# A change to a kernel

A Trainium2 kernel in raw Bass. Each change is traced through the code before it is run; then its result is given, and at the end why.

## The inputs

From the reference program:

~~~python
kernel_name = 'mk_conv_seq_d4_conv_nhwc512_r4_fe2bd6'
~~~

The reference program's inputs, by name, type and shape:

~~~text
x: float32 [8, 16, 16, 128]
L0_conv_Wq: float32 [128, 16]
L0_conv_bq: float32 [16]
L0_conv_Wk: float32 [128, 16]
L0_conv_bk: float32 [16]
L0_conv_Wv: float32 [128, 128]
L0_conv_bv: float32 [128]
L0_conv_gamma: float32 [1]
L1_conv_w1: float32 [2, 8, 16, 16]
L1_conv_b1: float32 [2, 8, 16]
L1_conv_w2: float32 [2, 8, 16, 16]
L1_conv_b2: float32 [2, 8, 16]
L2_conv_Wq: float32 [128, 16]
L2_conv_bq: float32 [16]
L2_conv_Wk: float32 [128, 16]
L2_conv_bk: float32 [16]
L2_conv_Wv: float32 [128, 128]
L2_conv_bv: float32 [128]
L2_conv_gamma: float32 [1]
L3_conv_gn_gamma: float32 [128]
L3_conv_gn_beta: float32 [128]
L3_conv_wq: float32 [128, 128]
L3_conv_bq: float32 [128]
L3_conv_wk: float32 [128, 128]
L3_conv_bk: float32 [128]
L3_conv_wv: float32 [128, 128]
L3_conv_bv: float32 [128]
L3_conv_wo: float32 [128, 128]
L3_conv_bo: float32 [128]
~~~

## The kernel

This version passes the check below. Parts that the changes do not touch are left out, as marked.

~~~python
from collections import namedtuple
from contextlib import ExitStack
import numpy as np
import concourse.bass as bass
from concourse import mybir
BATCH, HEIGHT, WIDTH, C = 8, 16, 16, 128
TOKENS = HEIGHT * WIDTH
TILE = 128
TILES = TOKENS // TILE
LAYERS = 4
MIXER, NORMED = 1, 3
CQ = C // 8
CV = C + 1
BLOCKS, BS = 8, 16
GROUPS = 32
SHRINK = 0.01
WARM_UP = 3
EPS = 1e-6
SCALE3 = 1.0 / float(np.sqrt(np.float32(C)))
FMAX = 3.0e38
ROWS = [[0, 8, 1, 2, 3, 13, 14, 15], [4, 5, 6, 7, 9, 10, 11, 12]]
XT_LOADS = [(0, 1), (1, 2), (2, 4), (4, BATCH)]
X_LOADS = [(0, 2), (2, BATCH)]
FIXED = 4
HALF = (TILE // 2 + FIXED // 2, TILE // 2)
SUMS = sum(HALF)
FREQ = 2 * SUMS
# ... lines 28 to 46 left out
    def cas(a, n):
        t = 2.0 * np.pi * ((a % n) / n)
        return np.cos(t) + np.sin(t)
# ... lines 50 to 67 left out
CONSTANTS = ["cas", "forward", "backward", "mask", "half_average"]
CONSTANT_WIDTHS = [C, FREQ, TILES * TILE, C, C]
Job = namedtuple("Job", "layer image")
JOBS = [Job(layer, image) for layer in range(LAYERS) for image in range(BATCH)]
DRAIN = 3
def job_at(slot, back):
    return JOBS[slot - back] if 0 <= slot - back < len(JOBS) else None
def attends(job):
    return job is not None and job.layer != MIXER
def mixes(job):
    return job is not None and job.layer == MIXER
def scales(job):
    return attends(job) and job.layer > MIXER
def nth(job):
    before = job.layer - (job.layer > MIXER)
    return (0 if mixes(job) else before * BATCH) + job.image + 1
PREPARED = {1: "weights2", 2: "weights3", 3: "values3", 4: "bias3",
            5: "mixer0", 6: "mixer1", 7: "mixer2", 8: "mixer3"}
WHEN = {name: k + 1 for k, name in enumerate(PREPARED.values())}
PAIR = 2
def completed_pair(job):
    if job is None or job.layer != NORMED - 1 or job.image % PAIR != PAIR - 1:
        return None
    return job.image // PAIR
SMALL_AT = {0: 0, 2: 3 * C + 1}
SMALL_WIDTH = 2 * (3 * C + 1)
COLUMNS = ["b1k", "b1n", "b2k", "b2n", "gn_gamma", "gn_beta", "bq3", "bv3",
           "gamma0", "gamma2"]
def build(nc, x_rows_d, x_t_d, ident_columns_d, constants_d, small_d, values0_d, values_d,
          blocks_d, layer3_d, out):
    fp32 = mybir.dt.float32
    ALU = mybir.AluOpType
    ACT = mybir.ActivationFunctionType
    ctx = ExitStack()
    with ctx:
        def sb(name, shape):
            return ctx.enter_context(nc.sbuf_tensor(name, shape, fp32))
        def sem(name):
            return ctx.enter_context(nc.semaphore(name))
        ident_columns = sb("ident_columns", [C, C + len(COLUMNS)])
        ident = ident_columns[:, 0:C]
        column = {n: ident_columns[:, C + k:C + k + 1] for k, n in enumerate(COLUMNS)}
        constants = sb("constants", [C, sum(CONSTANT_WIDTHS)])
        at, views = 0, {}
        for name, width in zip(CONSTANTS, CONSTANT_WIDTHS):
            views[name] = constants[:, at:at + width]
            at += width
        small = sb("small", [CQ, SMALL_WIDTH])
        values0 = sb("values0", [C, 2 * C])
        values = sb("values", [C, 3 * C])
        blocks = sb("blocks", [C, 2, 3, BS])
        layer3 = sb("layer3", [C, 4 * C + 1])
        uw = {n: sb(f"uw{n}", [C, C + 1]) for n in (0, 2, 3)}
        vw = {n: sb(f"vw{n}", [C, CV]) for n in (0, 2, 3)}
        vb = {n: sb(f"vb{n}", [C, CV]) for n in (0, 2, 3)}
        bq3_rows = sb("bq3_rows", [C, C])
# ... lines 124 to 139 left out
        negated = sb("negated", [TILE, 2, TILES, TOKENS])
        lowest = sb("lowest", [TILE, 2, TILES])
# ... lines 142 to 167 left out
        banks = ctx.enter_context(nc.psum_tensor("banks", [128, 8, 512], fp32))
        def half(job):
            return job.image % 2
        def energy_bank(job):
            return banks[:, half(job), :]
        u_bank, z_bank = banks[:, 2, 0:TOKENS], banks[:, 2, 0:FREQ]
        value_bank, w_bank = banks[:, 3, 0:TILES * CV], banks[:, 3, 0:FREQ]
        mixed_bank, g_bank = banks[:, 4, 0:TOKENS], banks[:, 4, 0:TOKENS]
        probs_t_bank, y_bank = banks[:, 5, :], banks[:, 5, 0:TOKENS]
        back_bank = banks[:, 6, 0:TOKENS]
        turned_bank = banks[:, 7, 0:TOKENS]
        prepared_bank = banks[:, 7, 0:C + 3]
        mean_bank, variance_bank = banks[:, 7, 0:PAIR], banks[:, 7, PAIR:2 * PAIR]
        ident_loaded = sem("ident_loaded")
        small_loaded = sem("small_loaded")
        values0_loaded = sem("values0_loaded")
        values_loaded = sem("values_loaded")
        blocks_loaded = sem("blocks_loaded")
# ... lines 186 to 188 left out
        x_loaded = [sem(f"x_loaded{k}") for k in range(len(X_LOADS))]
        stored = sem("stored")
        warm_up_ready = sem("warm_up_ready")
        weights0_psum = sem("weights0_psum")
        prepared_psum = sem("prepared_psum")
        weights_ready = {n: sem(f"weights_ready{n}") for n in (0, 2, 3)}
        rows3_ready = sem("rows3_ready")
        halves_made = sem("halves_made")
        diagonal_ready = sem("diagonal_ready")
        mixer_ready = sem("mixer_ready")
        pool_constants = sem("pool_constants")
        u_psum, u_ready = sem("u_psum"), sem("u_ready")
        v_psum, v_ready = sem("v_psum"), sem("v_ready")
        energy_psum, negated_ready = sem("energy_psum"), sem("negated_ready")
# ... lines 203 to 206 left out
        layer_done = {n: sem(f"layer_done{n}") for n in range(LAYERS)}
        z_psum, z_ready = sem("z_psum"), sem("z_ready")
# ... lines 209 to 213 left out
        turned_psum, turned_ready = sem("turned_psum"), sem("turned_ready")
        stats_ready, mean_sum_ready = sem("stats_ready"), sem("mean_sum_ready")
        group_mean_psum, group_mean_ready = sem("group_mean_psum"), sem("group_mean_ready")
        spread_steps, spread_ready = sem("spread_steps"), sem("spread_ready")
        variance_psum, group_var_ready = sem("variance_psum"), sem("group_var_ready")
        scale_steps, normed_ready = sem("scale_steps"), sem("normed_ready")
        def channels_first(job):
            if job.layer == 0:
                return xt_in[:, job.image, :]
            if job.layer == NORMED:
                return normed[:, job.image % 4, :]
            return stream[:, job.image, :]
        def wait_channels_first(engine, job):
            if job.layer == 0:
                engine.wait_ge(xt_loaded[[e > job.image for _, e in XT_LOADS].index(True)], 16)
            elif job.layer == NORMED:
                engine.wait_ge(normed_ready, job.image + 1)
            else:
                engine.wait_ge(layer_done[MIXER], job.image + 1)
# ... lines 233 to 235 left out
        def flat(t):
            return t.rearrange("p t k -> p (t k)")
        def halves(columns):
            return columns.rearrange("p (a b) -> p a b", a=2)
        block = ctx.enter_context(nc.Block())
        def load_xt(engine, k):
            begin, end = XT_LOADS[k]
            engine.dma_start(flat(xt_in[:, begin:end]),
                             x_t_d[:, begin * TOKENS:end * TOKENS]).then_inc(xt_loaded[k], 16)
        def load_x(engine, k):
            begin, end = X_LOADS[k]
            at = TILES * C
            engine.dma_start(rows[:, begin:end].rearrange("p b t c -> p (b t c)"),
                             x_rows_d[:, begin * at:end * at]).then_inc(x_loaded[k], 16)
        def store(engine, i, at, tokens):
            engine.dma_start(out[:, i, at:at + tokens],
                             stream[:, i, at:at + tokens]).then_inc(stored, 16)
        @block.sync
        def _(sp):
            sp.dma_start(small[:, :], small_d).then_inc(small_loaded, 16)
            for k in range(len(XT_LOADS)):
                load_xt(sp, k)
            sp.dma_start(blocks[:, :, :, :], blocks_d).then_inc(blocks_loaded, 16)
            sp.dma_start(constants[:, :], constants_d).then_inc(constants_loaded, 16)
            for i in range(BATCH - 1):
                sp.wait_ge(layer_done[NORMED], i + 1)
                store(sp, i, 0, TOKENS)
            sp.wait_ge(layer_done[NORMED], BATCH)
            store(sp, BATCH - 1, 0, TILE)
            sp.wait_ge(stored, (BATCH + 1) * 16)
# ... lines 266 to 346 left out
            def slot(now):
                ahead, back1 = job_at(now, -1), job_at(now, 1)
                spread_pair, scale_pair = (completed_pair(job_at(now, k)) for k in (5, 6))
                if spread_pair is not None:
                    channel_spreads(spread_pair)
                if scale_pair is not None:
                    norm_scales(scale_pair)
                if ahead is not None and ahead.layer == NORMED:
                    normalize(ahead)
                if scales(back1):
                    scale_probs(back1)
# ... lines 358 to 364 left out
        def _(pe):
            def small_products(b, wq_t, bk_wk_t, bq, bq_rows):
                bk, wk_t = bk_wk_t[:, 0:1], bk_wk_t[:, 1:C + 1]
                nc.tensor.matmul(b[:, 0:C + 1], wq_t, bk_wk_t, start=True, stop=True)
                nc.tensor.matmul(b[:, C + 1:C + 2], wk_t, bq, start=True, stop=True)
                return nc.tensor.matmul(b[:, C + 2:C + 3], bq_rows, bk, start=True, stop=True)
            def plain_products(n, b):
                parts = small[:, SMALL_AT[n]:SMALL_AT[n] + SMALL_WIDTH // 2]
                return small_products(b, parts[:, 0:C], parts[:, C:2 * C + 1],
                                      parts[:, 2 * C + 1:2 * C + 2], parts[:, 2 * C + 1:3 * C + 1])
            def prepare(name):
                b = prepared_bank
                wv_t, wo = layer3[:, 2 * C + 1:3 * C + 1], layer3[:, 3 * C + 1:4 * C + 1]
                cas = views["cas"]
                a2, a2_t, b2_t = diagonal[:, 0, 1], diagonal[:, 0, 2], diagonal[:, 1, 2]
                if name == "weights2":
                    pe.wait_ge(weights_ready[0], 3)
                    mm = plain_products(2, b)
                elif name == "weights3":
                    pe.wait_ge(weights_ready[2], 3)
                    pe.wait_ge(layer3_loaded, 16)
                    pe.wait_ge(ident_loaded, 16)
                    pe.wait_ge(rows3_ready, 2)
                    mm = small_products(b, layer3[:, 0:C], layer3[:, C:2 * C + 1], column["bq3"],
                                        bq3_rows[:, :])
                elif name == "values3":
                    pe.wait_ge(weights_ready[3], 3)
                    mm = nc.tensor.matmul(b[:, 0:C], wv_t, wo, start=True, stop=True)
                elif name == "bias3":
                    pe.wait_ge(weights_ready[3], 4)
                    mm = nc.tensor.matmul(b[:, 0:C], bv3_rows[:, :], wo, start=True, stop=True)
                elif name == "mixer0":
                    pe.wait_ge(diagonal_ready, 7)
                    pe.wait_ge(weights_ready[3], 5)
                    mm = nc.tensor.matmul(b[:, 0:C], cas, diagonal[:, 0, 0], start=True, stop=True)
                elif name == "mixer1":
                    pe.wait_ge(mixer_ready, 1)
                    mm = nc.tensor.matmul(b[:, 0:C], cas, diagonal[:, 1, 0], start=True, stop=True)
                elif name == "mixer2":
                    pe.wait_ge(mixer_ready, 2)
                    mm = nc.tensor.matmul(b[:, 0:C], a2_t, i_plus_b[:, :], start=True, stop=True)
                else:
                    pe.wait_ge(mixer_ready, 3)
                    nc.tensor.matmul(b[:, 0:C], b2_t, i_plus_b[:, :], start=True, stop=False)
                    nc.tensor.matmul(b[:, 0:C], ident, a2, start=False, stop=True)
                    mm = nc.tensor.matmul(b[:, C:C + 1], i_plus_b[:, :], column["b2k"],
                                          start=True, stop=True)
                mm.then_inc(prepared_psum, 1)
            def project_u(job):
                wait_channels_first(pe, job)
                if job.image == 0:
                    pe.wait_ge(weights_ready[job.layer], 1)
                if job == Job(MIXER + 1, 0):
                    pe.wait_ge(z_ready, BATCH)
                elif nth(job) > 1:
                    pe.wait_ge(u_ready, nth(job) - 1)
                nc.tensor.matmul(u_bank, uw[job.layer][:, 0:C], channels_first(job),
                                 start=True, stop=True).then_inc(u_psum, 1)
            def project_v(job):
                if job.image == 0:
                    pe.wait_ge(weights_ready[job.layer], 5)
                if job == Job(MIXER + 1, 0):
                    pe.wait_ge(first_ready, BATCH)
                elif nth(job) > 1:
                    pe.wait_ge(v_ready, nth(job) - 1)
                for tile in range(TILES):
                    mm = nc.tensor.matmul(value_bank[:, tile * CV:(tile + 1) * CV],
                                          channels_first(job)[:, tile * TILE:(tile + 1) * TILE],
                                          vw[job.layer][:, :], start=True, stop=True)
                mm.then_inc(v_psum, 1)
            def energies(job):
                pe.wait_ge(u_ready, nth(job))
                for tile in range(TILES):
                    mm = nc.tensor.matmul(
                        energy_bank(job)[:, tile * TOKENS:(tile + 1) * TOKENS],
                        u[:, half(job), tile, :], channels_first(job), start=True, stop=True)
                mm.then_inc(energy_psum, 1)
            def transpose_probs(job):
                if job == JOBS[0]:
# ... lines 444 to 482 left out
            def forward_tokens(job):
                i = job.image
                pe.wait_ge(layer_done[0], i + 1)
                if i == 0:
                    pe.wait_ge(constants_loaded, 16)
                    pe.wait_ge(u_ready, BATCH)
                sums_and_differences = halves(z_bank)
                at = 0
                for tile in range(TILES):
                    pairs = HALF[tile]
# ... lines 493 to 539 left out
            def backward_tokens(job):
# ... lines 541 to 544 left out
                for tile in range(TILES):
                    mm = nc.tensor.matmul(back_bank[:, tile * TILE:(tile + 1) * TILE],
                                          g[:, half(job), tile, :],
                                          views["backward"][:, tile * TILE:(tile + 1) * TILE],
                                          start=True, stop=True)
                mm.then_inc(back_psum, 1)
            def turn(job):
                i = job.image
                if i == 0:
                    pe.wait_ge(mixer_ready, 6)
                else:
                    pe.wait_ge(turned_ready, i)
                for tile in range(TILES):
                    mm = nc.tensor.transpose(turned_bank[:, tile * TILE:(tile + 1) * TILE],
                                             rows[:, i, tile, :], ident)
                mm.then_inc(turned_psum, 1)
            def group_means(pair):
                pe.wait_ge(mean_sum_ready, pair + 1)
                if pair > 0:
                    pe.wait_ge(group_var_ready, pair)
                nc.tensor.matmul(mean_bank, views["half_average"],
                                 mean_sum[:, pair * PAIR:(pair + 1) * PAIR],
                                 start=True, stop=True).then_inc(group_mean_psum, 1)
            def group_variances(pair):
                pe.wait_ge(spread_ready, pair + 1)
                pe.wait_ge(group_mean_ready, pair + 1)
                nc.tensor.matmul(variance_bank, views["half_average"],
                                 spread[:, pair * PAIR:(pair + 1) * PAIR],
                                 start=True, stop=True).then_inc(variance_psum, 1)
            def slot(now):
                this, back1, back2, back3, back4, back5 = (job_at(now, k) for k in range(6))
                if mixes(this):
                    forward_tokens(this)
                if attends(back1):
                    energies(back1)
                if mixes(back3):
                    backward_channels(back3)
                if mixes(back2):
                    second_product(back2)
                if attends(this):
                    project_u(this)
                if attends(back3):
                    mix_values(back3)
                if mixes(this):
                    first_product(this)
                if attends(this):
                    project_v(this)
                if mixes(back3):
                    turn(back3)
                    backward_tokens(back3)
                if attends(back2):
                    transpose_probs(back2)
                if completed_pair(back4) is not None:
                    group_means(completed_pair(back4))
                if completed_pair(back5) is not None:
                    group_variances(completed_pair(back5))
                if now in PREPARED:
                    prepare(PREPARED[now])
            pe.wait_ge(warm_up_ready, 1)
            for _ in range(WARM_UP):
                nc.tensor.matmul(banks[:, 0, 0:TOKENS], warm_up[:, 0:C], warm_up[:, :],
                                 start=True, stop=True)
            pe.wait_ge(small_loaded, 16)
            plain_products(0, prepared_bank).then_inc(weights0_psum, 1)
            for now in range(len(JOBS) + DRAIN):
                slot(now)
        @block.scalar
        def _(act):
            def move_u(job):
                act.wait_ge(u_psum, nth(job))
                nc.scalar.activation(flat(u[:, half(job)]), u_bank, ACT.Identity,
                                     bias=uw[job.layer][:, C:C + 1]).then_inc(u_ready, 1)
            def exponents(job):
                for tile in range(TILES):
                    act.wait_ge(negated_ready, (nth(job) - 1) * TILES + tile + 1)
                    if tile == 0 and nth(job) > 2:
                        act.wait_ge(inverse_ready, (nth(job) - 2) * TILES)
                    nc.scalar.activation(probs[:, half(job), tile, :], negated[:, half(job), tile, :],
                                         ACT.Exp, bias=lowest[:, half(job), tile:tile + 1],
                                         scale=-1.0,
                                         accum_out=total[:, half(job), tile:tile + 1]).then_inc(
                                             probs_ready, 1)
# ... lines 627 to 649 left out
            def slot(now):
                this, back1, back2, back3 = (job_at(now, k) for k in range(4))
                if attends(back3):
                    move_probs(back3)
                if mixes(this):
                    move_z(this)
                if mixes(back3):
                    move_g(back3)
                if attends(this):
                    move_u(this)
                if attends(back1):
                    exponents(back1)
                if mixes(back2):
                    shrink_top(back2)
                if mixes(this):
                    move_of_sums(this)
                if mixes(back3):
                    move_turned(back3)
# ... lines 668 to 671 left out
            load_x(act, 0)
            act.dma_start(values[:, :], values_d).then_inc(values_loaded, 16)
            act.dma_start(layer3[:, :], layer3_d).then_inc(layer3_loaded, 16)
            load_x(act, 1)
            for now in range(len(JOBS) + DRAIN):
                slot(now)
            act.wait_ge(layer_done[NORMED], BATCH)
            store(act, BATCH - 1, TILE, TILE)
        @block.vector
        def _(dve):
            def attention_weights(n, b):
                s = SCALE3 if n == 3 else 1.0
                nc.vector.tensor_scalar(uw[n][:, :], b[:, 1:C + 2], -s, None,
                                        ALU.mult).then_inc(weights_ready[n], 1)
                nc.vector.tensor_scalar(vw[n][:, C:CV], b[:, 0:1], s, None,
                                        ALU.mult).then_inc(weights_ready[n], 1)
                nc.vector.tensor_scalar(vb[n][:, C:CV], b[:, C + 2:C + 3], s, None,
                                        ALU.mult).then_inc(weights_ready[n], 1)
            def gated_values(n):
                loaded = values0 if n == 0 else values
                gamma = column["gamma0" if n == 0 else "gamma2"]
                dve.wait_ge(values0_loaded if n == 0 else values_loaded, 16)
                nc.vector.tensor_scalar(vw[n][:, 0:C], loaded[:, 0:C], gamma, None,
                                        ALU.mult).then_inc(weights_ready[n], 1)
                nc.vector.tensor_scalar(vb[n][:, 0:C], loaded[:, C:2 * C], gamma,
                                        None, ALU.mult).then_inc(weights_ready[n], 1)
            def take_prepared(name):
                dve.wait_ge(prepared_psum, WHEN[name])
                b = prepared_bank
                if name == "weights2":
                    attention_weights(2, b)
                elif name == "weights3":
                    attention_weights(3, b)
                elif name == "values3":
                    nc.vector.tensor_copy(vw[3][:, 0:C], b[:, 0:C]).then_inc(weights_ready[3], 1)
                elif name == "bias3":
                    dve.wait_ge(values_loaded, 16)
                    nc.vector.tensor_tensor(vb[3][:, 0:C], b[:, 0:C], values[:, 2 * C:3 * C],
                                            ALU.add).then_inc(weights_ready[3], 1)
# ... lines 711 to 715 left out
                        nc.vector.tensor_scalar(y_bias[:, k:k + 1], b[:, C:C + 1], column["b2n"],
                                                sign * SHRINK, ALU.add, ALU.add).then_inc(
                                                    mixer_ready, 1)
            def move_v(job):
                if job.image == 0:
                    dve.wait_ge(weights_ready[job.layer], 5)
                dve.wait_ge(v_psum, nth(job))
                nc.vector.tensor_tensor(
                    v[:, job.image % 4], value_bank.rearrange("p (t k) -> p t k", t=TILES),
                    vb[job.layer][:, :].unsqueeze(1).to_broadcast([TILE, TILES, CV]),
                    ALU.add).then_inc(v_ready, 1)
            def negate_energies(job):
                dve.wait_ge(v_ready, nth(job))
                dve.wait_ge(energy_psum, nth(job))
                for tile in range(TILES):
                    nc.vector.tensor_scalar(
                        negated[:, half(job), tile, :],
                        energy_bank(job)[:, tile * TOKENS:(tile + 1) * TOKENS],
                        v[:, job.image % 4, tile, C:CV], FMAX, ALU.subtract, ALU.min,
                        accum_out=lowest[:, half(job), tile:tile + 1]).then_inc(negated_ready, 1)
            def invert_total(job, tile):
                dve.wait_ge(probs_ready, (nth(job) - 1) * TILES + tile + 1)
# ... lines 738 to 763 left out
            def sum_means(pair):
                this = slice(pair * PAIR, (pair + 1) * PAIR)
                dve.wait_ge(stats_ready, (pair + 1) * PAIR)
                nc.vector.tensor_tensor(mean_sum[:, this], stats[:, this, 0, 1],
                                        stats[:, this, 1, 1], ALU.add).then_inc(mean_sum_ready, 1)
            def move_means(pair):
                dve.wait_ge(group_mean_psum, pair + 1)
                nc.vector.tensor_copy(group_mean[:, pair * PAIR:(pair + 1) * PAIR],
                                      mean_bank).then_inc(group_mean_ready, 1)
            def shifted_variance(pair):
                dve.wait_ge(variance_psum, pair + 1)
                nc.vector.tensor_scalar(group_var[:, pair * PAIR:(pair + 1) * PAIR],
                                        variance_bank, EPS, None,
                                        ALU.add).then_inc(group_var_ready, 1)
            def shrink(job):
                i = job.image
                dve.wait_ge(y_top_ready, i + 1)
                if i == 0:
                    dve.wait_ge(mixer_ready, 6)
                nc.vector.scalar_tensor_tensor(
                    y[:, half(job)], y_bank, y_bias[:, 1:2], y_top[:, half(job)], ALU.add,
                    ALU.min).then_inc(y_ready, 1)
# ... lines 786 to 808 left out
            def slot(now):
                this, back1, back2, back3 = (job_at(now, k) for k in range(4))
                moved_pair, shifted_pair = (completed_pair(job_at(now, k)) for k in (5, 6))
                if moved_pair is not None:
                    move_means(moved_pair)
                if shifted_pair is not None:
                    shifted_variance(shifted_pair)
                if attends(back1):
                    negate_energies(back1)
                if attends(back3):
                    add_residual(back3)
                if attends(back1):
                    invert_total(back1, 0)
                if mixes(back2):
                    shrink(back2)
                if attends(this):
                    move_v(this)
                if attends(back1):
                    invert_total(back1, 1)
                if mixes(this):
                    partners_results(this)
                    activate(this)
                if back3 is not None and back3.layer == NORMED - 1:
                    channel_stats(back3)
                if completed_pair(back3) is not None:
                    sum_means(completed_pair(back3))
                if mixes(back3):
                    add_turned(back3)
                if now in PREPARED:
                    take_prepared(PREPARED[now])
                if now == 2:
                    gated_values(2)
            nc.vector.memset(warm_up[:, :], 0.0).then_inc(warm_up_ready, 1)
            dve.wait_ge(weights0_psum, 1)
            attention_weights(0, prepared_bank)
            dve.wait_ge(ident_loaded, 16)
            gated_values(0)
            for now in range(len(JOBS) + DRAIN):
                slot(now)
def kernel(**inputs):
# ... lines 849 to 851 left out
    tables = {k: t.astype(np.float32) for k, t in shape_constants().items()}
    def side_by_side(parts):
        return np.ascontiguousarray(np.concatenate(parts, axis=1))
    def small(n):
        bq, bk = a[f"L{n}_conv_bq"], a[f"L{n}_conv_bk"]
        return [a[f"L{n}_conv_Wq"].T, bk[:, None], a[f"L{n}_conv_Wk"].T,
                np.broadcast_to(bq[:, None], (CQ, C))]
    def rows(bias):
        return np.broadcast_to(bias[None, :], (C, C))
    def stacked(w):
        return w.transpose(1, 2, 0, 3).reshape(C, 2, BS)
    w1, w2 = a["L1_conv_w1"], a["L1_conv_w2"]
    b1, b2 = a["L1_conv_b1"].reshape(2, C), a["L1_conv_b2"].reshape(2, C)
    cols = [b1[0], b1[1], b2[0], b2[1], a["L3_conv_gn_gamma"], a["L3_conv_gn_beta"],
            a["L3_conv_bq"], a["L3_conv_bv"],
            np.broadcast_to(a["L0_conv_gamma"], (C,)), np.broadcast_to(a["L2_conv_gamma"], (C,))]
    x = a["x"][:, np.array(ROWS)].reshape(BATCH, TILES, TILE, C)
    arrays = {
        "x_rows": np.ascontiguousarray(x.transpose(2, 0, 1, 3)).reshape(TILE, -1),
        "x_t": np.ascontiguousarray(x.transpose(3, 0, 1, 2)).reshape(C, -1),
        "ident_columns": side_by_side([tables["ident"], np.stack(cols, axis=1)]),
        "constants": side_by_side([tables[n] for n in CONSTANTS]),
        "small": side_by_side(small(0) + small(2)),
        "values0": side_by_side([a["L0_conv_Wv"], rows(a["L0_conv_bv"])]),
        "values": side_by_side([a["L2_conv_Wv"], rows(a["L2_conv_bv"]),
                                rows(a["L3_conv_bo"])]),
# ... lines 878 to 883 left out
    args = [nc.dram_tensor(f"in_{n}", t.shape, mybir.dt.float32, kind="ExternalInput").ap()
            for n, t in arrays.items()]
    out = nc.dram_tensor("out", (C, BATCH, TOKENS), mybir.dt.float32,
# ... lines 887 to 892 left out
~~~

## The check

Each version is built for the chip and then run in the instruction-level simulator with its race detector on. The run must end, and the outputs must be finite and agree with the reference within bounds. A version can fail by a data race, a semaphore race, a deadlock, NaN or inf, wrong values, a read of memory that it has not written, or a refusal by the build. The simulator fills memory that was never written with NaN and refuses most reads of bytes that still belong to an earlier tile. The race detector takes semaphore waits and drains, with what follows from them, as order. Queue order serves between TensorE's matmuls and transposes, except in the row-tile case below; on another engine it does not order a compute instruction's write after an earlier compute instruction's read, whatever the distance. It also counts as data races, when nothing orders them, two engines on one PSUM bank and 32-partition quadrant, reads included; two matmuls from different row tiles of one tiling mode into one bank and quadrant; and two Pool instructions in which different Q7 cores both read or both write the same 16 partitions, the cores being counted from each operand's start partition. A wait on an engine's compute instruction covers its earlier compute instructions. Most reads of SBUF or PSUM bytes last written under another tensor's name are refused, padding included.

## Change 1, to the kernel above

~~~diff
--- before.py
+++ after.py
@@ -81,19 +81,27 @@
 def nth(job):
     before = job.layer - (job.layer > MIXER)
     return (0 if mixes(job) else before * BATCH) + job.image + 1
-PREPARED = {1: "weights2", 2: "weights3", 3: "values3", 4: "bias3",
-            5: "mixer0", 6: "mixer1", 7: "mixer2", 8: "mixer3"}
-WHEN = {name: k + 1 for k, name in enumerate(PREPARED.values())}
+PREPARED = {1: "weights3", 2: "values3", 3: "bias3",
+            4: "mixer0", 5: "mixer1", 6: "mixer2", 7: "mixer3"}
 PAIR = 2
+MEANS_AT = 4
 def completed_pair(job):
     if job is None or job.layer != NORMED - 1 or job.image % PAIR != PAIR - 1:
         return None
     return job.image // PAIR
-SMALL_AT = {0: 0, 2: 3 * C + 1}
-SMALL_WIDTH = 2 * (3 * C + 1)
+GROUP = 32
+GROUPED = C // GROUP
 COLUMNS = ["b1k", "b1n", "b2k", "b2n", "gn_gamma", "gn_beta", "bq3", "bv3",
-           "gamma0", "gamma2"]
-def build(nc, x_rows_d, x_t_d, ident_columns_d, constants_d, small_d, values0_d, values_d,
+           "gamma0", "gamma2", "bq0", "bk0", "bq2", "bk2"]
+def sides_until(slot):
+    made = [now for now in PREPARED]
+    for pair in range(BATCH // PAIR):
+        last = (NORMED - 1) * BATCH + pair * PAIR + PAIR - 1
+        made += [last + MEANS_AT, last + MEANS_AT + 1]
+    return sum(now <= slot for now in made)
+def is_plain(job):
+    return attends(job) and job.layer != NORMED
+def build(nc, x_rows_d, x_t_d, ident_columns_d, constants_d, plain_d, values0_d, values_d,
           blocks_d, layer3_d, out):
     fp32 = mybir.dt.float32
     ALU = mybir.AluOpType
@@ -112,12 +120,12 @@
         for name, width in zip(CONSTANTS, CONSTANT_WIDTHS):
             views[name] = constants[:, at:at + width]
             at += width
-        small = sb("small", [CQ, SMALL_WIDTH])
+        plain = sb("plain", [C, 2, 2, GROUP])
         values0 = sb("values0", [C, 2 * C])
         values = sb("values", [C, 3 * C])
         blocks = sb("blocks", [C, 2, 3, BS])
         layer3 = sb("layer3", [C, 4 * C + 1])
-        uw = {n: sb(f"uw{n}", [C, C + 1]) for n in (0, 2, 3)}
+        uw = sb("uw", [C, C + 1])
         vw = {n: sb(f"vw{n}", [C, CV]) for n in (0, 2, 3)}
         vb = {n: sb(f"vb{n}", [C, CV]) for n in (0, 2, 3)}
         bq3_rows = sb("bq3_rows", [C, C])
@@ -168,18 +176,21 @@
         banks = ctx.enter_context(nc.psum_tensor("banks", [128, 8, 512], fp32))
         def half(job):
             return job.image % 2
+        QUARTER_BANKS = [0, 1, 6, 7]
         def energy_bank(job):
             return banks[:, half(job), :]
+        def energy_pair(tile):
+            at = QUARTER_BANKS[2 * tile]
+            return banks[:, at:at + 2, 0:TILE]
         u_bank, z_bank = banks[:, 2, 0:TOKENS], banks[:, 2, 0:FREQ]
+        prepared_bank = banks[:, 2, 0:C + 3]
+        mean_bank, variance_bank = banks[:, 2, 0:PAIR], banks[:, 2, PAIR:2 * PAIR]
         value_bank, w_bank = banks[:, 3, 0:TILES * CV], banks[:, 3, 0:FREQ]
         mixed_bank, g_bank = banks[:, 4, 0:TOKENS], banks[:, 4, 0:TOKENS]
         probs_t_bank, y_bank = banks[:, 5, :], banks[:, 5, 0:TOKENS]
-        back_bank = banks[:, 6, 0:TOKENS]
-        turned_bank = banks[:, 7, 0:TOKENS]
-        prepared_bank = banks[:, 7, 0:C + 3]
-        mean_bank, variance_bank = banks[:, 7, 0:PAIR], banks[:, 7, PAIR:2 * PAIR]
+        back_bank, turned_bank = banks[:, 6, 0:TOKENS], banks[:, 7, 0:TOKENS]
         ident_loaded = sem("ident_loaded")
-        small_loaded = sem("small_loaded")
+        plain_loaded = sem("plain_loaded")
         values0_loaded = sem("values0_loaded")
         values_loaded = sem("values_loaded")
         blocks_loaded = sem("blocks_loaded")
@@ -189,9 +200,9 @@
         x_loaded = [sem(f"x_loaded{k}") for k in range(len(X_LOADS))]
         stored = sem("stored")
         warm_up_ready = sem("warm_up_ready")
-        weights0_psum = sem("weights0_psum")
-        prepared_psum = sem("prepared_psum")
+        side_psum, side_taken = sem("side_psum"), sem("side_taken")
         weights_ready = {n: sem(f"weights_ready{n}") for n in (0, 2, 3)}
+        weights_parts = {0: 2, 2: 2, 3: 5}
         rows3_ready = sem("rows3_ready")
         halves_made = sem("halves_made")
         diagonal_ready = sem("diagonal_ready")
@@ -252,7 +263,7 @@
                              stream[:, i, at:at + tokens]).then_inc(stored, 16)
         @block.sync
         def _(sp):
-            sp.dma_start(small[:, :], small_d).then_inc(small_loaded, 16)
+            sp.dma_start(plain[:, :, :, :], plain_d).then_inc(plain_loaded, 16)
             for k in range(len(XT_LOADS)):
                 load_xt(sp, k)
             sp.dma_start(blocks[:, :, :, :], blocks_d).then_inc(blocks_loaded, 16)
@@ -368,72 +379,87 @@
                 nc.tensor.matmul(b[:, 0:C + 1], wq_t, bk_wk_t, start=True, stop=True)
                 nc.tensor.matmul(b[:, C + 1:C + 2], wk_t, bq, start=True, stop=True)
                 return nc.tensor.matmul(b[:, C + 2:C + 3], bq_rows, bk, start=True, stop=True)
-            def plain_products(n, b):
-                parts = small[:, SMALL_AT[n]:SMALL_AT[n] + SMALL_WIDTH // 2]
-                return small_products(b, parts[:, 0:C], parts[:, C:2 * C + 1],
-                                      parts[:, 2 * C + 1:2 * C + 2], parts[:, 2 * C + 1:3 * C + 1])
             def prepare(name):
                 b = prepared_bank
                 wv_t, wo = layer3[:, 2 * C + 1:3 * C + 1], layer3[:, 3 * C + 1:4 * C + 1]
                 cas = views["cas"]
                 a2, a2_t, b2_t = diagonal[:, 0, 1], diagonal[:, 0, 2], diagonal[:, 1, 2]
-                if name == "weights2":
-                    pe.wait_ge(weights_ready[0], 3)
-                    mm = plain_products(2, b)
-                elif name == "weights3":
-                    pe.wait_ge(weights_ready[2], 3)
+                if name == "weights3":
                     pe.wait_ge(layer3_loaded, 16)
                     pe.wait_ge(ident_loaded, 16)
                     pe.wait_ge(rows3_ready, 2)
                     mm = small_products(b, layer3[:, 0:C], layer3[:, C:2 * C + 1], column["bq3"],
                                         bq3_rows[:, :])
                 elif name == "values3":
-                    pe.wait_ge(weights_ready[3], 3)
                     mm = nc.tensor.matmul(b[:, 0:C], wv_t, wo, start=True, stop=True)
                 elif name == "bias3":
-                    pe.wait_ge(weights_ready[3], 4)
                     mm = nc.tensor.matmul(b[:, 0:C], bv3_rows[:, :], wo, start=True, stop=True)
                 elif name == "mixer0":
                     pe.wait_ge(diagonal_ready, 7)
-                    pe.wait_ge(weights_ready[3], 5)
                     mm = nc.tensor.matmul(b[:, 0:C], cas, diagonal[:, 0, 0], start=True, stop=True)
                 elif name == "mixer1":
-                    pe.wait_ge(mixer_ready, 1)
                     mm = nc.tensor.matmul(b[:, 0:C], cas, diagonal[:, 1, 0], start=True, stop=True)
                 elif name == "mixer2":
-                    pe.wait_ge(mixer_ready, 2)
                     mm = nc.tensor.matmul(b[:, 0:C], a2_t, i_plus_b[:, :], start=True, stop=True)
                 else:
-                    pe.wait_ge(mixer_ready, 3)
                     nc.tensor.matmul(b[:, 0:C], b2_t, i_plus_b[:, :], start=True, stop=False)
                     nc.tensor.matmul(b[:, 0:C], ident, a2, start=False, stop=True)
                     mm = nc.tensor.matmul(b[:, C:C + 1], i_plus_b[:, :], column["b2k"],
                                           start=True, stop=True)
-                mm.then_inc(prepared_psum, 1)
-            def project_u(job):
+                mm.then_inc(side_psum, 1)
+            def project_u(job, now):
                 wait_channels_first(pe, job)
-                if job.image == 0:
-                    pe.wait_ge(weights_ready[job.layer], 1)
                 if job == Job(MIXER + 1, 0):
                     pe.wait_ge(z_ready, BATCH)
                 elif nth(job) > 1:
                     pe.wait_ge(u_ready, nth(job) - 1)
-                nc.tensor.matmul(u_bank, uw[job.layer][:, 0:C], channels_first(job),
-                                 start=True, stop=True).then_inc(u_psum, 1)
+                if sides_until(now - 1):
+                    pe.wait_ge(side_taken, sides_until(now - 1))
+                source = channels_first(job)
+                if is_plain(job):
+                    for which in range(2):
+                        for group in range(GROUPED):
+                            tile = group % TILES if which else group // TILES
+                            at = group * GROUP
+                            mm = nc.tensor.matmul(
+                                u_bank[at:at + GROUP, which * TILE:(which + 1) * TILE],
+                                plain[:, job.layer // 2, which],
+                                source[:, tile * TILE:(tile + 1) * TILE], start=True, stop=True)
+                else:
+                    if job.image == 0:
+                        pe.wait_ge(weights_ready[job.layer], 1)
+                    mm = nc.tensor.matmul(u_bank, uw[:, 0:C], source, start=True, stop=True)
+                mm.then_inc(u_psum, 1)
             def project_v(job):
                 if job.image == 0:
-                    pe.wait_ge(weights_ready[job.layer], 5)
+                    pe.wait_ge(weights_ready[job.layer], weights_parts[job.layer])
                 if job == Job(MIXER + 1, 0):
                     pe.wait_ge(first_ready, BATCH)
                 elif nth(job) > 1:
                     pe.wait_ge(v_ready, nth(job) - 1)
-                for tile in range(TILES):
-                    mm = nc.tensor.matmul(value_bank[:, tile * CV:(tile + 1) * CV],
+                width = CV if job.layer == NORMED else C
+                for tile in range(TILES):
+                    mm = nc.tensor.matmul(value_bank[:, tile * CV:tile * CV + width],
                                           channels_first(job)[:, tile * TILE:(tile + 1) * TILE],
-                                          vw[job.layer][:, :], start=True, stop=True)
+                                          vw[job.layer][:, 0:width], start=True, stop=True)
                 mm.then_inc(v_psum, 1)
             def energies(job):
                 pe.wait_ge(u_ready, nth(job))
+                if is_plain(job):
+                    if job.layer == MIXER + 1 and job.image < DRAIN:
+                        pe.wait_ge(layer_done[MIXER], BATCH - 2 + job.image)
+                        pe.wait_ge(turned_ready, BATCH - 2 + job.image)
+                    if nth(job) > 1:
+                        pe.wait_ge(negated_ready, (nth(job) - 1) * TILES)
+                    for group in range(GROUPED):
+                        own = slice(group * GROUP, group * GROUP + CQ)
+                        mm = nc.tensor.matmul(banks[:, QUARTER_BANKS[group], 0:TILE],
+                                              u[own, half(job), 0, :], u[own, half(job), 1, :],
+                                              start=True, stop=True)
+                    mm.then_inc(energy_psum, 1)
+                    return
+                if job.image == 0:
+                    pe.wait_ge(negated_ready, (nth(job) - 1) * TILES)
                 for tile in range(TILES):
                     mm = nc.tensor.matmul(
                         energy_bank(job)[:, tile * TOKENS:(tile + 1) * TOKENS],
@@ -486,6 +512,7 @@
                 if i == 0:
                     pe.wait_ge(constants_loaded, 16)
                     pe.wait_ge(u_ready, BATCH)
+                    pe.wait_ge(side_taken, len(PREPARED))
                 sums_and_differences = halves(z_bank)
                 at = 0
                 for tile in range(TILES):
@@ -552,25 +579,26 @@
                 i = job.image
                 if i == 0:
                     pe.wait_ge(mixer_ready, 6)
+                    pe.wait_ge(negated_ready, BATCH * TILES)
                 else:
                     pe.wait_ge(turned_ready, i)
+                    pe.wait_ge(layer_done[MIXER], i)
+                if i >= BATCH - 2:
+                    pe.wait_ge(negated_ready, nth(Job(MIXER + 1, i - (BATCH - 2))) * TILES)
                 for tile in range(TILES):
                     mm = nc.tensor.transpose(turned_bank[:, tile * TILE:(tile + 1) * TILE],
                                              rows[:, i, tile, :], ident)
                 mm.then_inc(turned_psum, 1)
             def group_means(pair):
                 pe.wait_ge(mean_sum_ready, pair + 1)
-                if pair > 0:
-                    pe.wait_ge(group_var_ready, pair)
                 nc.tensor.matmul(mean_bank, views["half_average"],
                                  mean_sum[:, pair * PAIR:(pair + 1) * PAIR],
-                                 start=True, stop=True).then_inc(group_mean_psum, 1)
+                                 start=True, stop=True).then_inc(side_psum, 1)
             def group_variances(pair):
                 pe.wait_ge(spread_ready, pair + 1)
-                pe.wait_ge(group_mean_ready, pair + 1)
                 nc.tensor.matmul(variance_bank, views["half_average"],
                                  spread[:, pair * PAIR:(pair + 1) * PAIR],
-                                 start=True, stop=True).then_inc(variance_psum, 1)
+                                 start=True, stop=True).then_inc(side_psum, 1)
             def slot(now):
                 this, back1, back2, back3, back4, back5 = (job_at(now, k) for k in range(6))
                 if mixes(this):
@@ -582,7 +610,7 @@
                 if mixes(back2):
                     second_product(back2)
                 if attends(this):
-                    project_u(this)
+                    project_u(this, now)
                 if attends(back3):
                     mix_values(back3)
                 if mixes(this):
@@ -594,6 +622,8 @@
                     backward_tokens(back3)
                 if attends(back2):
                     transpose_probs(back2)
+                if sides_until(now) > sides_until(now - 1):
+                    pe.wait_ge(u_ready, nth(this))
                 if completed_pair(back4) is not None:
                     group_means(completed_pair(back4))
                 if completed_pair(back5) is not None:
@@ -604,16 +634,22 @@
             for _ in range(WARM_UP):
                 nc.tensor.matmul(banks[:, 0, 0:TOKENS], warm_up[:, 0:C], warm_up[:, :],
                                  start=True, stop=True)
-            pe.wait_ge(small_loaded, 16)
-            plain_products(0, prepared_bank).then_inc(weights0_psum, 1)
+            pe.wait_ge(plain_loaded, 16)
             for now in range(len(JOBS) + DRAIN):
                 slot(now)
         @block.scalar
         def _(act):
             def move_u(job):
                 act.wait_ge(u_psum, nth(job))
-                nc.scalar.activation(flat(u[:, half(job)]), u_bank, ACT.Identity,
-                                     bias=uw[job.layer][:, C:C + 1]).then_inc(u_ready, 1)
+                if is_plain(job):
+                    for which, name in enumerate(("bq", "bk")):
+                        move = nc.scalar.activation(
+                            u[:, half(job), which], u_bank[:, which * TILE:(which + 1) * TILE],
+                            ACT.Identity, bias=column[f"{name}{job.layer}"])
+                else:
+                    move = nc.scalar.activation(flat(u[:, half(job)]), u_bank, ACT.Identity,
+                                                bias=uw[:, C:C + 1])
+                move.then_inc(u_ready, 1)
             def exponents(job):
                 for tile in range(TILES):
                     act.wait_ge(negated_ready, (nth(job) - 1) * TILES + tile + 1)
@@ -673,20 +709,20 @@
             act.dma_start(values[:, :], values_d).then_inc(values_loaded, 16)
             act.dma_start(layer3[:, :], layer3_d).then_inc(layer3_loaded, 16)
             load_x(act, 1)
+            act.wait_ge(ident_loaded, 16)
             for now in range(len(JOBS) + DRAIN):
                 slot(now)
             act.wait_ge(layer_done[NORMED], BATCH)
             store(act, BATCH - 1, TILE, TILE)
         @block.vector
         def _(dve):
-            def attention_weights(n, b):
-                s = SCALE3 if n == 3 else 1.0
-                nc.vector.tensor_scalar(uw[n][:, :], b[:, 1:C + 2], -s, None,
-                                        ALU.mult).then_inc(weights_ready[n], 1)
-                nc.vector.tensor_scalar(vw[n][:, C:CV], b[:, 0:1], s, None,
-                                        ALU.mult).then_inc(weights_ready[n], 1)
-                nc.vector.tensor_scalar(vb[n][:, C:CV], b[:, C + 2:C + 3], s, None,
-                                        ALU.mult).then_inc(weights_ready[n], 1)
+            def attention_weights(b):
+                nc.vector.tensor_scalar(uw[:, :], b[:, 1:C + 2], -SCALE3, None,
+                                        ALU.mult).then_inc(weights_ready[3], 1)
+                nc.vector.tensor_scalar(vw[3][:, C:CV], b[:, 0:1], SCALE3, None,
+                                        ALU.mult).then_inc(weights_ready[3], 1)
+                nc.vector.tensor_scalar(vb[3][:, C:CV], b[:, C + 2:C + 3], SCALE3, None,
+                                        ALU.mult).then_inc(weights_ready[3], 1)
             def gated_values(n):
                 loaded = values0 if n == 0 else values
                 gamma = column["gamma0" if n == 0 else "gamma2"]
@@ -696,12 +732,10 @@
                 nc.vector.tensor_scalar(vb[n][:, 0:C], loaded[:, C:2 * C], gamma,
                                         None, ALU.mult).then_inc(weights_ready[n], 1)
             def take_prepared(name):
-                dve.wait_ge(prepared_psum, WHEN[name])
+                dve.wait_ge(side_psum, list(PREPARED.values()).index(name) + 1)
                 b = prepared_bank
-                if name == "weights2":
-                    attention_weights(2, b)
-                elif name == "weights3":
-                    attention_weights(3, b)
+                if name == "weights3":
+                    attention_weights(b)
                 elif name == "values3":
                     nc.vector.tensor_copy(vw[3][:, 0:C], b[:, 0:C]).then_inc(weights_ready[3], 1)
                 elif name == "bias3":
@@ -716,18 +750,33 @@
                         nc.vector.tensor_scalar(y_bias[:, k:k + 1], b[:, C:C + 1], column["b2n"],
                                                 sign * SHRINK, ALU.add, ALU.add).then_inc(
                                                     mixer_ready, 1)
+                made = {"weights3": (weights_ready[3], 3), "values3": (weights_ready[3], 4),
+                        "bias3": (weights_ready[3], 5), "mixer3": (mixer_ready, 6)}
+                ready, count = made.get(name, (mixer_ready, int(name[-1]) + 1))
+                dve.wait_ge(ready, count)
+                nc.vector.sem_inc(side_taken, 1)
             def move_v(job):
                 if job.image == 0:
-                    dve.wait_ge(weights_ready[job.layer], 5)
+                    dve.wait_ge(weights_ready[job.layer], weights_parts[job.layer])
                 dve.wait_ge(v_psum, nth(job))
+                width = CV if job.layer == NORMED else C
                 nc.vector.tensor_tensor(
-                    v[:, job.image % 4], value_bank.rearrange("p (t k) -> p t k", t=TILES),
-                    vb[job.layer][:, :].unsqueeze(1).to_broadcast([TILE, TILES, CV]),
+                    v[:, job.image % 4, :, 0:width],
+                    value_bank.rearrange("p (t k) -> p t k", t=TILES)[:, :, 0:width],
+                    vb[job.layer][:, 0:width].unsqueeze(1).to_broadcast([TILE, TILES, width]),
                     ALU.add).then_inc(v_ready, 1)
             def negate_energies(job):
-                dve.wait_ge(v_ready, nth(job))
+                if job.layer == NORMED:
+                    dve.wait_ge(v_ready, nth(job))
                 dve.wait_ge(energy_psum, nth(job))
                 for tile in range(TILES):
+                    if is_plain(job):
+                        nc.vector.tensor_scalar(
+                            negated[:, half(job), tile, :].rearrange("p (t k) -> p t k", t=TILES),
+                            energy_pair(tile), -1.0, FMAX, ALU.mult, ALU.min,
+                            accum_out=lowest[:, half(job), tile:tile + 1]).then_inc(
+                                negated_ready, 1)
+                        continue
                     nc.vector.tensor_scalar(
                         negated[:, half(job), tile, :],
                         energy_bank(job)[:, tile * TOKENS:(tile + 1) * TOKENS],
@@ -767,14 +816,18 @@
                 nc.vector.tensor_tensor(mean_sum[:, this], stats[:, this, 0, 1],
                                         stats[:, this, 1, 1], ALU.add).then_inc(mean_sum_ready, 1)
             def move_means(pair):
-                dve.wait_ge(group_mean_psum, pair + 1)
+                dve.wait_ge(side_psum, len(PREPARED) + 2 * pair + 1)
                 nc.vector.tensor_copy(group_mean[:, pair * PAIR:(pair + 1) * PAIR],
                                       mean_bank).then_inc(group_mean_ready, 1)
+                dve.wait_ge(group_mean_ready, pair + 1)
+                nc.vector.sem_inc(side_taken, 1)
             def shifted_variance(pair):
-                dve.wait_ge(variance_psum, pair + 1)
+                dve.wait_ge(side_psum, len(PREPARED) + 2 * pair + 2)
                 nc.vector.tensor_scalar(group_var[:, pair * PAIR:(pair + 1) * PAIR],
                                         variance_bank, EPS, None,
                                         ALU.add).then_inc(group_var_ready, 1)
+                dve.wait_ge(group_var_ready, pair + 1)
+                nc.vector.sem_inc(side_taken, 1)
             def shrink(job):
                 i = job.image
                 dve.wait_ge(y_top_ready, i + 1)
@@ -839,8 +892,6 @@
                 if now == 2:
                     gated_values(2)
             nc.vector.memset(warm_up[:, :], 0.0).then_inc(warm_up_ready, 1)
-            dve.wait_ge(weights0_psum, 1)
-            attention_weights(0, prepared_bank)
             dve.wait_ge(ident_loaded, 16)
             gated_values(0)
             for now in range(len(JOBS) + DRAIN):
@@ -852,10 +903,8 @@
     tables = {k: t.astype(np.float32) for k, t in shape_constants().items()}
     def side_by_side(parts):
         return np.ascontiguousarray(np.concatenate(parts, axis=1))
-    def small(n):
-        bq, bk = a[f"L{n}_conv_bq"], a[f"L{n}_conv_bk"]
-        return [a[f"L{n}_conv_Wq"].T, bk[:, None], a[f"L{n}_conv_Wk"].T,
-                np.broadcast_to(bq[:, None], (CQ, C))]
+    def grouped(bias):
+        return np.tile(np.pad(bias, (0, GROUP - CQ)), GROUPED)
     def rows(bias):
         return np.broadcast_to(bias[None, :], (C, C))
     def stacked(w):
@@ -864,14 +913,18 @@
     b1, b2 = a["L1_conv_b1"].reshape(2, C), a["L1_conv_b2"].reshape(2, C)
     cols = [b1[0], b1[1], b2[0], b2[1], a["L3_conv_gn_gamma"], a["L3_conv_gn_beta"],
             a["L3_conv_bq"], a["L3_conv_bv"],
-            np.broadcast_to(a["L0_conv_gamma"], (C,)), np.broadcast_to(a["L2_conv_gamma"], (C,))]
+            np.broadcast_to(a["L0_conv_gamma"], (C,)), np.broadcast_to(a["L2_conv_gamma"], (C,)),
+            grouped(a["L0_conv_bq"]), grouped(a["L0_conv_bk"]), grouped(a["L2_conv_bq"]),
+            grouped(a["L2_conv_bk"])]
+    plain = np.stack([np.stack([a[f"L{n}_conv_{w}"] for w in ("Wq", "Wk")], axis=1)
+                      for n in (0, 2)], axis=1)
     x = a["x"][:, np.array(ROWS)].reshape(BATCH, TILES, TILE, C)
     arrays = {
         "x_rows": np.ascontiguousarray(x.transpose(2, 0, 1, 3)).reshape(TILE, -1),
         "x_t": np.ascontiguousarray(x.transpose(3, 0, 1, 2)).reshape(C, -1),
         "ident_columns": side_by_side([tables["ident"], np.stack(cols, axis=1)]),
         "constants": side_by_side([tables[n] for n in CONSTANTS]),
-        "small": side_by_side(small(0) + small(2)),
+        "plain": np.ascontiguousarray(np.pad(plain, ((0, 0), (0, 0), (0, 0), (0, GROUP - CQ)))),
         "values0": side_by_side([a["L0_conv_Wv"], rows(a["L0_conv_bv"])]),
         "values": side_by_side([a["L2_conv_Wv"], rows(a["L2_conv_bv"]),
                                 rows(a["L3_conv_bo"])]),
~~~

### Trace

1. Diff hunks, in order.
 - Tables: `PREPARED` loses "weights2", so slots 1..7 now hold seven names. `sides_until`, `is_plain` and four more `COLUMNS` are added.
 - SBUF: `small` is replaced by `plain` [128,2,2,32], and three `uw` tensors become one.
 - PSUM: prepared, mean and variance views move from bank 7 to bank 2. Plain energies use banks 0, 1, 6, 7.
 - Semaphores: `side_psum`/`side_taken` replace four old ones, and `weights_parts` is added.
 - SP: loads `plain`.
 - PE: `prepare`, `project_u`, `project_v`, `energies`, `forward_tokens`, `turn`, group products and `slot` change.
 - ACT: `move_u` does two activations, and a wait on `ident_loaded` is added.
 - DVE: `attention_weights`, `take_prepared`, `move_v`, `negate_energies`, `move_means` and `shifted_variance` change; the prologue loses `weights0_psum`.
 - Host: `grouped`, `plain`, `cols`.

2. Arithmetic of the plain layers. Group g gets q of tile g//2 (`group // TILES`) and k of tile g%2 (`group % TILES`). `QUARTER_BANKS` puts g=0,1,2,3 in banks 0,1,6,7. `energy_pair(0)` is banks 0:2, `energy_pair(1)` banks 6:8, each 0:128, so pair `tile` holds q tile `tile` against k tiles 0 and 1 in order. Rows were q tokens before: `b[:, 1:C+1]` is Wq Wk^T, and u carries its transpose times x. Rows are still q tokens. The old form was −E minus the bias column; the new one is E times −1.0, so `negated` is −E again and `lowest` its minimum through the same final `ALU.min`. The values agree.

3. Host shapes. Wq and Wk [128,16] stack to (128,2,16), then (128,2,2,16), padded to 32. `plain[:, job.layer // 2, which]` picks index 0 for layer 0 and 1 for layer 2. `grouped` gives 32·4 = 128 bias rows with zeros in rows 16..31 of each group. `CONSTANTS` does not change, and `ident_columns` grows to 142 columns on both sides. No mismatch.

4. Operand legality. `u_bank[at:at+32, ...]` starts at partition 0, 32, 64 or 96, with K=128. `u[own, ...]` has 16 partitions starting at the same four places. The Trainium skill (TensorE page) allows those four starts, and makes the output's start the column tile. The DVE read is a step of one bank then 128 unit elements on the same partitions, and the output view is [128,2,128] too. `nc.vector.sem_inc` is not used in the printed original; no printed line shows the builder refusing it.

5. Row tiles: can two of them meet in one bank? Group g always uses row tile g and bank `QUARTER_BANKS[g]`, so the four go to four banks. Warm-up writes bank 0 with the full array; `pe.wait_ge(u_ready, 1)` comes after a `project_u` that follows warm-up, so it covers it. Layer 3 uses banks 0 and 1 with full rows; image 0 waits `negated_ready` ≥ 16·2 = 32, meaning every layer 2 energy was written and read.

6. Banks 6 and 7 between energies and the mixer. First trip: `turn` of job 8 at slot 11 waits `negated_ready` 16, all of layer 0. Overlap: at slot 17, `energies(16)` waits `layer_done[MIXER]` 6 and `turned_ready` 6; jobs 8..13 were turned by slot 16, exactly six. Then `turn(14)` (i=6) waits nth(Job(2,0))·2 = 18. Slot 18 uses 7, 7 and then 20; slot 19 uses 8, 8. `backward_tokens` follows `turn` on the queue, so bank 6 is free as well. The full bodies of `add_turned` and `move_turned` are left out; the name counts are taken as printed. Separation holds.

7. Does that handshake deadlock? DVE slot 17 calls `negate_energies(16)` near its top, before `add_turned(14)`. It needs `energy_psum` 9, which PE issued before `turn(14)`. DVE slot 16 needs only PE slot 16 work. So 18 arrives without the turn of job 14.

8. Bank 2 sharing, slots 1..7. After `project_u(this)` PE waits `u_ready` nth(this), so ACT has read bank 2; then `prepare` writes. DVE reads, waits for its own completion count, then `sem_inc(side_taken)`. Slot now+1's `project_u` waits `sides_until(now)`. At slot 1 the count is 0 and skipped; slot 2 waits 1; slot 7 waits 6. `forward_tokens` at slot 8 waits 7. The counts 3, 4, 5 for `weights_ready[3]` match three, one and one increments. For the mixer, 1, 2, 3 match the removed PE waits and 6 matches `turn`; lines inside are left out.

9. Removed waits. "mixer1" to "mixer3" lost their `mixer_ready` waits. At slot 7 `project_u` has already waited `side_taken` 6, which follows `mixer_ready` 3. "values3" and "bias3" likewise stand behind 1 and 2. `rows3_ready` is still taken by "weights3".

10. Means and variances. Pairs end at jobs 17, 19, 21, 23; PE makes sides at slots 21 to 28 alternately, so `side_psum` is 7+2·pair+1, then +2. DVE takes means at slot 22, at the start of the slot. Can PE slot 22 starve it? PE's `project_u(22)` waits `side_taken` 8, and DVE reaches it after slot 21, which needs only PE slot 21 work. Slot 23 waits 9, from `shifted_variance` at DVE slot 23's start. Last: slot 28 makes the eighth, and `project_u(29)` waits 15. Each side slot holds an attending job, so `nth(this)` is defined. No cycle.

11. Reuse of `u` and `negated`. ACT writes `u[half]` for job n after `u_psum`, which follows `energies(n-1)` on PE and so also n-2. The second activation carries the increment and a wait on it covers the first. `negate_energies(n)` follows `invert_total(n-2)`, which waited on the exponents. The dropped `v_ready` wait is harmless for plain layers because v column C is no longer read there.

12. First reads. All 128 rows of `u_bank` are written by four column groups. `plain` is awaited by PE, the bias columns by ACT. `move_v` reads only `0:width`, which `project_v` wrote. `mix_values` is left out, so whether it reads column C is not settled; energies were its printed use.

13. Weighing. No certain failure was found. The riskiest access is the reuse of banks 6 and 7 at slots 17 to 19, closed by `pe.wait_ge(negated_ready, nth(Job(MIXER + 1, i - (BATCH - 2))) * TILES)` with the `layer_done`/`turned_ready` waits. The residual risk is in `sem_inc` and left-out lines. The forecast is a pass.

Verdict before the run: it passes the check (chance of passing: 83 in 100).

### Result

The version passed the check. It also gave the right result on a Trainium2 chip.

## Why change 1 passed

A near version failed with a data race:

~~~text
PsumBankConflict: PSUM bank conflict (core 0): DVE READ(banks) and the earlier PE WRITE(banks) both use PSUM bank 2, partitions 0-31, and nothing orders them: the earlier instruction is PE instruction #168 and engine DVE is only synchronized with PE instructions through #166.
Prior Instruction I-509 :  PE Matmult out=[dt.float32@banks_set+1090:[[4096, 128], [130, 2], [1, 64]]] in=[dt.float32@constants_set+260:[[900, 128], [1, 128]], dt.float32@rows_set+128:[[2048, 128], [1, 128]]] start_tensor_calc=True stop_tensor_calc=True tile_size=(128, 128) tile_position=(0, 0)  update:S[z_psum]++1
[cut]
~~~

From that version to this one:

~~~diff
--- before.py
+++ after.py
@@ -513,4 +513,5 @@
                     pe.wait_ge(constants_loaded, 16)
                     pe.wait_ge(u_ready, BATCH)
+                    pe.wait_ge(side_taken, len(PREPARED))
                 sums_and_differences = halves(z_bank)
                 at = 0
~~~

The fragile place is PSUM bank 2, which now holds u, z and `prepared_bank`. At slot 7 PE writes "mixer3" there, and at slot 8 `forward_tokens` for job 8 writes z into the same bank. Its other printed waits, `layer_done[0]` at 1, `constants_loaded` and `u_ready` at 8, do not follow from DVE's take of "mixer3". `pe.wait_ge(side_taken, len(PREPARED))` asks for 7. DVE raises that count only after `dve.wait_ge(ready, count)`, which for "mixer3" is `mixer_ready` at 6.

The near version lacks exactly this line. Its message names a PE write to bank 2 with `update:S[z_psum]++1`. The output offset 1090 is 2·512 + 66, so this is the tile 1 matmul of `forward_tokens`, reading `rows_set+128`, tile 1 of image 0. The DVE reader is likely `take_prepared("mixer3")`; the message does not print that instruction, but it says DVE was ordered only through PE #166 and the write is #168.

The rule comes from the check and the message: two engines on one bank and quadrant need an order, reads included. The Trainium skill (PSUM page) says the same of the hardware, which does not arbitrate. Later slots are guarded by `project_u` waiting on `sides_until(now - 1)`.

The trace in hindsight. The forecast was right. Step 8 decided it: it follows all seven preparations and states "`forward_tokens` at slot 8 waits 7", the very line the near version lacks. Step 13 ranked the reuse of banks 6 and 7 as the riskiest access, while the near run shows bank 2 at slot 8 failing; that reuse was closed with correct counts in step 6 (6 and 18, then 7 and 20). The pass settles two open doubts: the build takes `nc.vector.sem_inc`, and the reduced `0:width` of `move_v` harms no result. Steps 6, 8 and 12 leaned on left-out bodies and said so.

To carry over. When a scratch view moves into a PSUM bank that another product also uses, check that each next PE writer of that bank, including the first one of a new phase, waits for a count raised after the other engine's last read of it.
